# A change to a kernel

A Trainium2 kernel in raw Bass. Each change is traced through the code before it is run; then its result is given, and at the end why.

## The inputs

The reference program's inputs, by name, type and shape:

~~~text
x: float32 [16, 64, 512]
ctx_4096: float32 [16, 64, 512]
fside_Bx32xSxS2_0: float32 [16, 32, 64, 64]
mask_1x1xSxS2_ff0: float32 [1, 1, 64, 64]
mask_BxSxS2_bk0: bool [16, 64, 64]
L0_xattn_q_proj_w: float32 [4096, 512]
L0_xattn_k_proj_w: float32 [1024, 512]
L0_xattn_v_proj_w: float32 [1024, 512]
L0_xattn_o_proj_w: float32 [512, 4096]
L0_xattn_q_norm_w: float32 [128]
L0_xattn_k_norm_w: float32 [128]
L0_ffn_weight: float32 [512, 512]
L0_ffn_bias: float32 [512]
L0_ffn_gate_w: float32 [8, 512]
L0_ffn_in_channel_scale: float32 [8, 512]
L0_ffn_out_channel_scale: float32 [8, 512]
L1_xattn_Wq: float32 [512, 512]
L1_xattn_bq: float32 [512]
L1_xattn_Wk: float32 [512, 512]
L1_xattn_bk: float32 [512]
L1_ffn_W_base: float32 [512, 512]
L1_ffn_b_base: float32 [512]
L1_ffn_enc0: float32 [32, 512]
L1_ffn_enc1: float32 [8, 512]
L1_ffn_coefs0: float32 [3, 512, 32]
L1_ffn_coefs1: float32 [3, 512, 8]
L1_ffn_mask0: bool [3, 512, 32]
L1_ffn_mask1: bool [3, 512, 8]
L2_xattn_Wq: float32 [512, 4096]
L2_xattn_Wk: float32 [512, 4096]
L2_xattn_Wv: float32 [512, 4096]
L2_xattn_Wo: float32 [4096, 512]
L2_ffn_W_base: float32 [512, 512]
L2_ffn_b_base: float32 [512]
L2_ffn_W_gate: float32 [8, 512]
L2_ffn_W_thr: float32 [512]
L2_ffn_b_thr: float32 [1]
L2_ffn_A_w: float32 [8, 16, 512]
L2_ffn_B_w: float32 [8, 512, 16]
L3_xattn_Wq: float32 [512, 4096]
L3_xattn_Wk: float32 [512, 512]
L3_xattn_Wv: float32 [512, 512]
L3_xattn_Wo: float32 [4096, 512]
L3_ffn_W_base: float32 [512, 512]
L3_ffn_b_base: float32 [512]
L3_ffn_W_router: float32 [8, 512]
L3_ffn_A: float32 [8, 16, 512]
L3_ffn_B: float32 [8, 512, 16]
~~~

## The kernel

This version passes the check below. Parts that the changes do not touch are left out, as marked.

~~~python
import math
from contextlib import ExitStack
import concourse.bass as bass
from concourse import mybir
FP32 = mybir.dt.float32
FP16 = mybir.dt.float16
BF16 = mybir.dt.bfloat16
U8 = mybir.dt.uint8
U32 = mybir.dt.uint32
ALU = mybir.AluOpType
ACT = mybir.ActivationFunctionType
AX = mybir.AxisListType
RMAX = bass.bass_isa.ReduceOp.max
P = 128
B, S, D = 16, 64, 512
TOK = B * S
TILES = TOK // P
KC = D // P
HG = 4
# ... lines 20 to 28 left out
E8, R16 = 8, 16
# ... lines 30 to 35 left out
class Signal:
    def __init__(self, sem, base=0):
        self.sem, self.base = sem, base
    def by(self, value):
        if isinstance(value, int):
            value = max(value, 0)
        return self.sem, value + self.base
class Chain:
    def __init__(self, signal):
        self.own, self.sem, self.count, self.base, self.per = signal, signal.sem, 0, 0, 0
    def next(self, t=0):
        self.count += 1
        return self.own.by(at(t, self.per, self.base + self.count) if self.per else self.base + self.count)
# ... lines 49 to 61 left out
class Attention:
    CHAIN = {"dve": {0: 0, 2: 16, 3: 8}, "pool": {0: 17, 2: 13, 3: 10}}
    MOVED = UNITS - 6
    def __init__(self, k, layer, dram, before, before_count):
        self.k, self.layer, self.dram = k, layer, dram
        self.before, self.before_count = before, before_count
        self.tiles = {0: ["Q0", "Q1", "Q2", "Q3", "K0", "V0"],
                      2: [f"{w}{h}" for w in "QKV" for h in range(4)],
                      3: [f"Q{h}" for h in range(4)]}[layer]
        self.NT = len(self.tiles)
        self.per_slot = {6: [2, 2, 1, 1], 12: [3] * 4, 4: [1] * 4}[self.NT]
        self.pre = ["q", "k", "v"] if layer != 3 else ["k", "v", "q"]
        self.kinds = {0: ["o", "k", "q", "v"], 2: ["o", "q", "k", "v"], 3: ["o", "q"]}[layer]
        self.NP, self.NK = len(self.pre), len(self.kinds)
        self.moved = layer in (0, 2, 3)
        names = ["raw0", "raw1", "w_ss", "w_tot", "w_scale", "w_fac", "w_hi", "w_lo", "misc", "misc_read",
                 "proj", "proj_hi", "proj_lo", "scores", "biased", "top", "exped", "rinv", "probs",
                 "turned", "split_hi", "split_lo", "mixed", "mixed_hi", "mixed_lo", "outp", "xadd",
                 "stat", "rstd", "xn", "xt", "xt_hi", "xt_lo", "dve", "pool"]
        names += ["pt0", "pt1"] if self.moved else []
        names += {0: ["k_tot", "k_rs", "k_n", "k_nhi", "k_nlo", "q_tot", "q_rs"],
                  2: ["bias0", "bias1", "bias_sum", "masks"],
                  3: ["kv", "kv_hi", "kv_lo", "ctx_in", "ctx_hi", "ctx_lo", "kv_scale"]}[layer]
        self.misc_per = self.NK + (4 if layer == 0 else 0)
        slabs = self.NP + 7 * self.NK + 1
        totals = dict.fromkeys(("w_ss", "w_tot", "w_scale", "w_fac", "w_hi", "w_lo"), slabs)
        totals |= {"raw0": 16 * ((slabs + 1) // 2), "raw1": 16 * (slabs // 2)}
        totals |= dict.fromkeys(("stat", "rstd"), TILES if layer else 0)
        totals |= dict.fromkeys(("misc", "misc_read"), self.NP + 7 * self.misc_per + 1 + (4 if layer == 0 else 0))
        totals |= dict.fromkeys(("proj", "proj_hi", "proj_lo"), 16 * self.NT)
        totals |= dict.fromkeys(("xn", "xt", "xt_hi", "xt_lo"), TILES)
        totals |= dict.fromkeys(("scores", "top", "exped", "rinv", "probs", "split_hi", "split_lo",
                                 "mixed", "mixed_hi", "mixed_lo", "outp", "xadd"), UNITS)
        totals |= {"turned": UNITS - self.MOVED if self.moved else UNITS}
        totals |= {"pt0": 16 * ((self.MOVED + 1) // 2), "pt1": 16 * (self.MOVED // 2)} if self.moved else {}
        totals |= {"biased": 0 if layer == 3 else UNITS}
        self.s = k.signals(f"a{layer}", names, totals)
        self.own, self.ch = Chain(self.s["pool"]), Chain(self.s["dve"])
        self.misc_total = self.NP + 7 * self.misc_per + 1 + (4 if layer == 0 else 0)
        self.packed = layer != 2
        self.keys = S if layer == 0 else P
# ... lines 103 to 240 left out
    def xt(self, part, c, lo, n):
# ... lines 242 to 261 left out
    def sp(self, sp):
        k, s = self.k, self.s
        def bias(t, b):
# ... lines 265 to 304 left out
    def squares(self, act, kind, j, par, raw_count, free=None):
# ... lines 306 to 310 left out
        act.activation(junk, self.raw(j, kind), ACT.Square,
                       accum_out=self.k.w_ss[:, j % 2:j % 2 + 1]).then_inc(s["w_ss"].sem, 1)
# ... lines 313 to 320 left out
    def ctx_high(self, act, c):
# ... lines 322 to 324 left out
        act.activation(k.hid_ctx(0, c), k.ctx_in_view(c), ACT.Copy, scale=k.joint[:, 0:1]).then_inc(s["ctx_hi"].sem, 1)
    def act_step(self, act, t):
        if 2 <= t:
            self.turn_high(act, t - 2)
        if self.layer == 3 and 3 <= t < 3 + KC:
            self.ctx_high(act, t - 3)
    def turn_bank(self, t):
        return self.k.bank[4 + t % 2 if self.layer == 0 and t >= 4 else t % 2]
    def turn_high(self, act, t):
        k, s = self.k, self.s
        act.wait_ge(*s["xt"].by(t + 1))
        if self.layer == 3:
            act.activation(k.hid_lat(0, t), self.turn_bank(t)[:, :].rearrange("p (c b n) -> p c b n", c=KC, b=2),
                           ACT.Copy).then_inc(s["xt_hi"].sem, 1)
        else:
            act.activation(k.xt[:, 0, :, t * P:(t + 1) * P], self.turn_bank(t)[:, :].rearrange("p (c n) -> p c n", c=KC),
                           ACT.Copy).then_inc(s["xt_hi"].sem, 1)
    def act(self, act):
        k, s = self.k, self.s
        bank = k.bank
        if self.layer == 3:
            for m in range(32):
                act.wait_ge(*s["kv"].by(m + 1))
                act.activation(k.kv3(m, 0), bank[m % 2][:, :], ACT.Copy).then_inc(s["kv_hi"].sem, 1)
        def emit(t, events):
            for e in events:
# ... lines 351 to 372 left out
                elif e[0] in ("tile", "evict"):
# ... lines 374 to 381 left out
                    if self.layer == 0 and name == "K0":
# ... lines 383 to 388 left out
                        act.activation(k.kraw[:, :], src, ACT.Copy).then_inc(s["proj_hi"].sem, 1)
# ... lines 390 to 404 left out
                    act.activation(self.dest(name, part, 0), self.shaped(name, src), ACT.Copy).then_inc(s["proj_hi"].sem, 1)
# ... lines 406 to 410 left out
                elif e[0] == "scores":
# ... lines 412 to 417 left out
                    for h in range(HG):
                        cols = slice(h * self.keys, (h + 1) * self.keys)
                        if self.layer == 3:
                            qk = k.qk[:, self.group(t, b):self.group(t, b) + 1]
                            ins = act.activation(k.E[:, b % 2, cols], bank[2 + b % 2][:, cols], ACT.Exp,
                                                 bias=k.nmax2[:, b % 2, h:h + 1], scale=qk,
                                                 accum_out=k.rsum[:, b % 2, h:h + 1])
                        else:
                            ins = act.activation(k.E[:, b % 2, cols], k.Sm[:, b % 2, cols], ACT.Exp,
                                                 bias=k.nmax[:, b % 2, h:h + 1],
                                                 accum_out=k.rsum[:, b % 2, h:h + 1])
                    ins.then_inc(s["exped"].sem, 1)
                elif e[0] == "turn":
# ... lines 431 to 433 left out
                    act.activation(self.pt_dst(b, 0), bank[4][:, 0:self.keys * HG], ACT.Copy).then_inc(s["split_hi"].sem, 1)
# ... lines 435 to 440 left out
                elif e[0] == "mix":
# ... lines 442 to 444 left out
                    act.activation(self.mix_dst(b, 0), self.mix_src(), ACT.Copy).then_inc(s["mixed_hi"].sem, 1)
# ... lines 446 to 484 left out
    def turn(self, pe, t):
        k, s = self.k, self.s
        pe.wait_ge(*s["xn"].by(t + 1))
# ... lines 488 to 490 left out
        ins.then_inc(s["xt"].sem, 1)
    def pe(self, pe):
        k, s, bank = self.k, self.s, self.k.bank
# ... lines 494 to 660 left out
    def total(self, dve, j, count):
# ... lines 662 to 665 left out
    def low(self, dve, kind, j, par, count):
        dve.wait_ge(*self.s["w_hi"].by(count))
        dve.wait_ge(*self.s["w_fac"].by(count))
        dve.scalar_tensor_tensor(out=self.slab(kind, par, 1), in0=self.raw(j, kind),
                                 scalar=self.k.w_scale[:, j % 2:j % 2 + 1], in1=self.slab(kind, par, 0),
                                 op0=ALU.mult, op1=ALU.subtract).then_inc(self.s["w_lo"].sem, 1)
# ... lines 672 to 675 left out
    def norm(self, dve, t):
        k, s = self.k, self.s
        dve.wait_ge(*s["xt"].by(t - 1))
        dve.tensor_scalar(k.Sm[:, t % 2, :], k.x[:, t, :], k.mv[:, t, 0:1], k.rstd[:, t:t + 1],
                          ALU.subtract, ALU.mult).then_inc(s["xn"].sem, 1)
    def stat(self, dve, t):
        k, s, ch = self.k, self.s, self.ch
# ... lines 683 to 687 left out
        dve.tensor_scalar(k.var[:, t:t + 1], k.mv[:, t, 1:2], EPS, None, ALU.add).then_inc(s["stat"].sem, 1)
    def ctx_low(self, dve, c):
        k, s = self.k, self.s
        dve.wait_ge(*s["ctx_hi"].by(c + 1))
        dve.scalar_tensor_tensor(out=k.hid_ctx(1, c), in0=k.ctx_in_view(c), scalar=k.joint[:, 0:1], in1=k.hid_ctx(0, c),
                                 op0=ALU.mult, op1=ALU.subtract).then_inc(s["ctx_lo"].sem, 1)
    def dve_step(self, dve, t):
        if t < TILES:
            self.stat(dve, t)
        if 1 <= t <= TILES:
            dve.wait_ge(*self.s["rstd"].by(t))
# ... lines 699 to 706 left out
    def turn_low(self, dve, t):
        k, s = self.k, self.s
        dve.wait_ge(*s["xt_hi"].by(t + 1))
        if self.layer == 3:
            dve.tensor_tensor(k.hid_lat(1, t), self.turn_bank(t)[:, :].rearrange("p (c b n) -> p c b n", c=KC, b=2),
                              k.hid_lat(0, t), ALU.subtract).then_inc(s["xt_lo"].sem, 1)
        else:
            dve.tensor_tensor(k.xt[:, 1, :, t * P:(t + 1) * P], self.turn_bank(t)[:, :].rearrange("p (c n) -> p c n", c=KC),
                              k.xt[:, 0, :, t * P:(t + 1) * P], ALU.subtract).then_inc(s["xt_lo"].sem, 1)
    def dve(self, dve):
        k, s, bank = self.k, self.s, self.k.bank
        ch = self.ch
# ... lines 719 to 722 left out
        if self.layer == 2:
            dve.wait_ge(*s["xt"].by(TILES))
            dve.memset(k.Sm[:, :, :], -LARGE).then_inc(ch.sem, 1)
            dve.wait_ge(*ch.next())
        if self.layer == 3:
            for m in range(32):
                dve.wait_ge(*s["kv_hi"].by(m + 1))
                dve.tensor_tensor(k.kv3(m, 1), bank[m % 2][:, :], k.kv3(m, 0), ALU.subtract).then_inc(s["kv_lo"].sem, 1)
        def emit(t, events):
            par = parity(t)
            for e in events:
# ... lines 734 to 737 left out
                elif e[0] == "w_sum":
                    _, n, misc = e
                    self.total(dve, self.NP + n + self.NK * par, at(t, self.misc_per, self.NP + misc + 1))
# ... lines 741 to 744 left out
                elif e[0] in ("tile", "evict"):
# ... lines 746 to 750 left out
                    elif self.layer == 0 and name[0] == "V":
                        for q in range(2):
                            own = slice(q * S, (q + 1) * S)
                            ins = dve.tensor_tensor(k.V[own, 1, part, q, :], bank[m % 2][own, :], k.V[own, 0, part, q, :],
                                                    ALU.subtract)
                        ins.then_inc(s["proj_lo"].sem, 1)
                    else:
                        ins = dve.tensor_tensor(self.dest(name, part, 1), self.shaped(name, bank[m % 2][:, :]),
                                                self.dest(name, part, 0), ALU.subtract)
                        if self.layer == 0 and name[0] == "Q":
                            full, high, low = self.squared(int(name[1]))
                            ins = dve.tensor_tensor(low, full, high, ALU.subtract)
# ... lines 763 to 769 left out
                elif e[0] == "k_read":
                    _, misc, part = e
                    dve.wait_ge(*s["k_nhi"].by(at(t, 2, part + 1)))
                    dve.scalar_tensor_tensor(out=k.dest("K0", part, 1), in0=bank[7][:, :], scalar=k.wqk[:, 0:1],
                                             in1=k.dest("K0", part, 0), op0=ALU.mult,
                                             op1=ALU.subtract).then_inc(s["k_nlo"].sem, 1)
# ... lines 776 to 840 left out
                elif e[0] == "turn":
                    b = e[1]
                    dve.wait_ge(*s["split_hi"].by(at(t, 8, b + 1)))
                    dve.tensor_tensor(self.pt_dst(b, 1), bank[4][:, 0:self.keys * HG], self.pt_dst(b, 0),
                                      ALU.subtract).then_inc(s["split_lo"].sem, 1)
                elif e[0] == "split_lo":
                    b = e[1]
                    dve.wait_ge(*s["split_hi"].by(at(t, 8, b + 1)))
                    dve.tensor_tensor(self.split_dst(b, 1), k.E[:, b % 2, 0:self.keys * HG], self.split_dst(b, 0),
                                      ALU.subtract).then_inc(s["split_lo"].sem, 1)
                elif e[0] == "mix":
                    b = e[1]
                    dve.wait_ge(*s["mixed_hi"].by(at(t, 8, b + 1)))
                    dve.tensor_tensor(self.mix_dst(b, 1), self.mix_src(), self.mix_dst(b, 0),
                                      ALU.subtract).then_inc(s["mixed_lo"].sem, 1)
                elif e[0] == "out":
# ... lines 857 to 859 left out
                    dve.scalar_tensor_tensor(out=k.x[:, pair, :], in0=bank[6][:, :], scalar=k.osc[:, g:g + 1],
# ... lines 861 to 868 left out
    def scales(self, pool, kind, j, par, count, slab, t=0):
# ... lines 870 to 874 left out
        tot, sc = k.w_tot[:, i], k.w_scale[:, i]
# ... lines 876 to 878 left out
        tt(sc, tot, k.c_mhalf, ALU.pow, t)
        tt(sc, sc, k.c_cw, ALU.mult, t, s["w_scale"])
        tt(inv, tot, k.c_half, ALU.pow, t)
        pool.wait_ge(*s["w_scale"].by(slab))
        if kind == "o":
            tt(inv, inv, k.c_icw, ALU.mult, t)
            tt(k.tmp, inv, k.inv[2][:, 0:1] if self.layer == 3 else k.inv[2][:, kp], ALU.mult, t)
            tt(k.osc[:, kp], k.tmp, k.joint[:, 1:2] if self.layer == 3 else k.inv_c[:, 0:1], ALU.mult, t, fac)
        elif self.layer == 0 and kind in "qk":
            tt(inv, inv, k.c_icw, ALU.mult, t)
            if kind == "k":
                tt(k.tmp, sc, k.s_c[:, 0:1], ALU.mult, t)
                tt(k.tmp, k.tmp, k.tmp, ALU.mult, t)
            else:
                tt(k.tmp, sc, sc, ALU.mult, t)
            tt((k.eps_q if kind == "q" else k.eps_k)[:, kp], k.tmp, k.c_eps, ALU.mult, t, fac)
        elif self.layer == 2 and kind == "k":
            tt(inv, inv, k.c_icw, ALU.mult, t)
# ... lines 897 to 899 left out
        elif self.layer == 3 and kind == "q":
            tt(inv, inv, k.c_icw, ALU.mult, t)
# ... lines 902 to 905 left out
        else:
            tt(inv, inv, k.c_icw, ALU.mult, t, fac)
    def joint_scale(self, pool):
# ... lines 909 to 912 left out
        self.tt(pool, b, a, k.c_mhalf, ALU.pow)
        self.tt(pool, b, b, b, ALU.mult, 0, s["kv_scale"])
    def pool_step(self, pool, t):
        k, s = self.k, self.s
        if t % 2 == 0 and t // 2 < self.NP:
            j = t // 2
            pool.wait_ge(*s["w_lo"].by(j - 1))
            self.scales(pool, self.pre[j], j, 0, j + 1, j + 1)
        pool.wait_ge(*s["stat"].by(t + 1))
        r = k.rstd[:, t:t + 1]
        if self.layer == 3:
            self.tt(pool, r, k.var[:, t:t + 1], k.c_mhalf, ALU.pow)
            self.tt(pool, r, r, k.joint[:, 0:1], ALU.mult, 0, s["rstd"])
        else:
            self.tt(pool, r, k.var[:, t:t + 1], k.c_mhalf, ALU.pow, 0, s["rstd"])
    def pool(self, pool):
# ... lines 929 to 933 left out
        def emit(t, events):
            par = parity(t)
            for e in events:
                if e[0][:2] == "f_":
                    self.next.tail_pool(pool, e[0], e[1])
# ... lines 939 to 950 left out
                elif e[0] == "k_inv":
# ... lines 952 to 954 left out
                    tt(k.krs[:, :], k.ktot[:, :], k.c_mhalf.broadcast_to([P, 4]), ALU.pow, t, s["k_rs"])
# ... lines 956 to 959 left out
                elif e[0] == "q_sum":
                    _, misc, part = e
                    pool.wait_ge(*s["misc_read"].by(at(t, self.misc_per, self.NP + misc + 1)))
                    pool.wait_ge(*s["biased"].by(at(t, 8, 4 * part - 4)))
                    tt(k.rq[:, part, :], k.qtot2[:, :], k.c_mhalf.broadcast_to([P, 16]), ALU.pow, t)
                    tt(k.rq[:, part, :], k.rq[:, part, :], k.kscale[:, 0:1].broadcast_to([P, 16]), ALU.mult, t, s["q_rs"])
                elif e[0] == "scores" and self.layer == 2:
                    b = e[1]
                    i2, pair = b % 2, b % 8
                    pool.wait_ge(*(s["bias0"], s["bias1"])[i2].by(at(t, 64, 16 * (b // 2 + 1))))
                    bias = k.bias_in[:, i2, :].rearrange("p (h n) -> p h n", h=HG)
                    mask = k.mask2[:, pair:pair + 1, :].broadcast_to([P, HG, S])
                    tt(bias, bias, mask, ALU.add, t, s["bias_sum"])
                elif e[0] == "rinv":
                    b = e[1]
                    pool.wait_ge(*s["rinv"].by(at(t, 8, b + 1)))
                    E = k.E[:, b % 2, 0:HG * self.keys].rearrange("p (h n) -> p h n", h=HG)
                    r = k.rinv[:, b % 2, :].rearrange("p (h o) -> p h o", o=1).broadcast_to([P, HG, self.keys])
# ... lines 978 to 984 stand in the diff
        totals = {"stat": TILES, "rstd": TILES, "xn": TILES, "xt": TILES, "xt_s": TILES, "x": TILES, "xb": TILES}
        self.s = k.signals(name, self.NAMES + names, totals)
        self.ch, self.low_bank = Chain(self.s["dve"]), 0
    def stat(self, dve, t):
        k, s, ch = self.k, self.s, self.ch
        dve.wait_ge(*self.before.by(self.before_count + t))
        dve.bn_stats(k.bn[:, t, :], k.x[:, t, :]).then_inc(ch.sem, 1)
        dve.wait_ge(*ch.next())
        dve.bn_aggr(k.mv[:, t, :], k.bn[:, t, :]).then_inc(ch.sem, 1)
        dve.wait_ge(*ch.next())
        dve.tensor_scalar(k.var[:, t:t + 1], k.mv[:, t, 1:2], EPS, None, ALU.add).then_inc(s["stat"].sem, 1)
    def norm(self, dve, t):
        k, s = self.k, self.s
        dve.wait_ge(*s["rstd"].by(t + 1))
        dve.wait_ge(*s["xt"].by(t - 1))
        dve.tensor_scalar(self.xn[:, t % 2, :], k.x[:, t, :], k.mv[:, t, 0:1], k.rstd[:, t:t + 1],
                          ALU.subtract, ALU.mult).then_inc(s["xn"].sem, 1)
    def turn(self, pe, t):
        k, s = self.k, self.s
        pe.wait_ge(*s["xn"].by(t + 1))
        pe.wait_ge(*s["xt_s"].by(t - 1))
        for c in range(KC):
            ins = pe.transpose(k.bank[self.low_bank + t % 2][:, c * P:(c + 1) * P],
                               self.xn[:, t % 2, c * P:(c + 1) * P], k.ident[:, :])
        ins.then_inc(s["xt"].sem, 1)
    def keep_turned(self, act, t):
        k, s = self.k, self.s
        act.wait_ge(*s["xt"].by(t + 1))
        act.activation(self.xtf[:, :, t * P:(t + 1) * P], k.bank[self.low_bank + t % 2][:, :].rearrange("p (c n) -> p c n", c=KC),
                       ACT.Copy).then_inc(s["xt_s"].sem, 1)
    def inverse(self, pool, t):
        k, s = self.k, self.s
        pool.wait_ge(*s["stat"].by(t + 1))
        pool.tensor_tensor(k.rstd[:, t:t + 1], k.var[:, t:t + 1], k.c_mhalf, ALU.pow).then_inc(s["rstd"].sem, 1)
    def dve_step(self, dve, t):
        if t < TILES:
            self.stat(dve, t)
        if 1 <= t <= TILES:
            self.norm(dve, t - 1)
# ... lines 1024 to 1026 left out
    def act_step(self, act, t):
        if 2 <= t:
            self.keep_turned(act, t - 2)
    def pool_step(self, pool, t):
        self.inverse(pool, t)
def bc(col, n):
    return col.rearrange("p (m o) -> p m o", o=1).broadcast_to([col.shape[0], col.shape[-1], n])
class TailFFN(Front):
    TAIL = ["xb", "w_in", "lg", "lg_s", "top", "ex", "main"]
    def __init__(self, k, name, names, att, dram, columns, regions):
        super().__init__(k, name, self.TAIL + names, att.s["xadd"], UNITS - TILES + 1, dram)
        self.att, self.G, self.regions = att, columns, regions
        self.xtf = k.joint_parts[:, 0:2 * KC * TOK].bitcast(FP32).rearrange("p (c n) -> p c n", c=KC)
        if att.layer != 3:
            self.xtf = k.arena[:, 0:8192].rearrange("p (c n) -> p c n", c=KC)[:, :, 0:TOK]
        self.xn = self.take([2, D])
        self.narrow = self.take([KC, columns])
        self.lg = self.take([TILES, columns])
        self.bias = self.take([D])
    def take(self, shape):
        n = math.prod(shape)
        for r in self.regions:
            if r[2] - r[1] >= n:
                lo, r[1] = r[1], r[1] + n
                v = r[0][:, lo:lo + n]
                if len(shape) == 2:
                    return v.rearrange("p (a b) -> p a b", a=shape[0])
                if len(shape) == 3:
                    return v.rearrange("p (a b c) -> p a b c", a=shape[0], b=shape[1])
                return v
        raise ValueError(shape)
    def load_tail(self, sp):
        s, a = self.s, self.att
# ... lines 1060 to 1067 left out
    def tail_pool(self, pool, step, t):
        k, s = self.k, self.s
        if step == "f_stat":
            self.inverse(pool, t)
        elif step == "f_logit":
            if t == 0:
                pool.wait_ge(*s["w_in"].by(self.small_count()))
            pool.wait_ge(*s["xn"].by(t + 1))
            pool.tensor_tensor(k.x[:, t, :], k.x[:, t, :], self.bias[:, :], ALU.add).then_inc(s["xb"].sem, 1)
    def tail_act(self, act, step, t):
        k, s, bank = self.k, self.s, self.k.bank
        if step == "f_keep":
            self.keep_turned(act, t)
        elif step == "f_logit":
            act.wait_ge(*s["lg"].by(t + 1))
            act.activation(self.lg[:, t, :], bank[7][:, 0:self.G], ACT.Copy).then_inc(s["lg_s"].sem, 1)
    def tail_dve(self, dve, step, t):
        if step == "f_stat":
            self.stat(dve, t)
        elif step == "f_norm":
            self.norm(dve, t)
    def tail_pe(self, pe, step, t):
        k, s, bank = self.k, self.s, self.k.bank
        if step == "f_turn":
            if t == 0:
                pe.wait_ge(*self.att.s["proj_lo"].by(16 * self.att.NT))
            self.turn(pe, t)
        elif step == "f_logit":
            if t == 0:
                pe.wait_ge(*s["w_in"].by(self.small_count()))
                pe.wait_ge(*self.att.s["misc_read"].by(self.att.misc_total))
            pe.wait_ge(*s["xt_s"].by(t + 1))
            pe.wait_ge(*s["lg_s"].by(t))
            for c in range(KC):
                ins = pe.matmul(bank[7][:, 0:self.G], self.xtf[:, c, t * P:(t + 1) * P], self.narrow[:, c, :],
                                start=c == 0, stop=c == KC - 1)
# ... lines 1104 to 1116 stand in the diff
    def wide_loads(self):
        d = self.dram
        return [(self.w[:, :, :], d["w"]), (self.ics, d["ics"]), (self.ocs, d["ocs"])]
# ... lines 1120 to 1127 stand in the diff
        super().tail_dve(dve, step, t)
        if step == "f_stat" and 4 <= t <= 6:
            for c in {4: [0], 5: [1, 2], 6: [3]}[t]:
                self.sign(dve, c)
# ... lines 1132 to 1152 stand in the diff
        z, e, nm, sm = self.half(self.z, h), self.half(self.e, h), self.nm[:, four], self.sm[:, four]
        lg = self.lg[:, four, :]
        dve.wait_ge(*s["lg_s"].by(4 * h + 4))
        dve.tensor_reduce(nm, lg, AX.X, ALU.max, negate=True).then_inc(ch.sem, 1)
        dve.wait_ge(*ch.next())
        dve.tensor_tensor(z, lg, bc(nm, E8), ALU.add).then_inc(s["top"].sem, 1)
        dve.wait_ge(*s["ex"].by(h + 1))
        dve.tensor_reduce(nm, e, AX.X, ALU.add).then_inc(ch.sem, 1)
        dve.wait_ge(*ch.next())
        dve.reciprocal(sm, nm).then_inc(ch.sem, 1)
        dve.wait_ge(*ch.next())
        dve.tensor_tensor(e, e, bc(sm, E8), ALU.mult).then_inc(s["route"].sem, 1)
    def exps(self, act, h):
        s, cols = self.s, slice(32 * h, 32 * h + 32)
        act.wait_ge(*s["top"].by(h + 1))
        act.activation(self.e[:, cols], self.z[:, cols], ACT.Exp).then_inc(s["ex"].sem, 1)
    def turn_route(self, pe, h):
        k, s = self.k, self.s
        pe.wait_ge(*s["route"].by(h + 1))
        pe.wait_ge(*self.att.s["exped"].by(UNITS))
        for t in range(4 * h, 4 * h + 4):
            ins = pe.transpose(k.bank[2 + h][0:E8, (t % 4) * P:(t % 4 + 1) * P], self.e[:, t * E8:(t + 1) * E8],
                               k.ident[:, :])
        ins.then_inc(s["rt"].sem, 1)
    def keep(self, act, h):
        s = self.s
        act.wait_ge(*s["rt"].by(h + 1))
        act.activation(self.rt[:, h * 512:(h + 1) * 512], self.k.bank[2 + h][0:E8, :], ACT.Copy).then_inc(s["rt_s"].sem, 1)
    def out_bank(self, i):
        return self.k.bank[(6, 0)[i % 2]][:, :]
    def main_bank(self, i):
# ... lines 1184 to 1200 stand in the diff
            if i == 1:
# ... lines 1202 to 1215 stand in the diff
                self.next.dve_step(dve, j)
        self.next.dve_step(dve, TILES)
    def pe(self, pe):
        k, s, bank = self.k, self.s, self.k.bank
# ... lines 1220 to 1226 stand in the diff
                tok = slice(i * P, (i + 1) * P)
                pe.wait_ge(*s["rt_s"].by(i // 4 + 1))
                pe.wait_ge(*s["y"].by(i - 1))
                for c in range(KC):
# ... lines 1231 to 1248 stand in the diff
                        pe.wait_ge(*s["rt_s"].by(2))
                    self.next.pe_step(pe, j)
class NarrowAttention(Front):
    def __init__(self, k, ffn, dram):
        super().__init__(k, "x1", ["proj", "proj_s", "scores", "biased", "top", "ex", "rinv", "probs",
                                   "turned", "pt", "mixed"], ffn.s["x"], 1, dram)
        v = k.view
        self.ffn, self.low_bank, self.xn = ffn, 2, k.Sm
        self.xtf = k.arena[:, 0:8192].rearrange("p (c n) -> p c n", c=KC)[:, :, TOK:2 * TOK]
        self.K, self.Q = v(8192, [KC, TOK]), v(12288, [KC, TOK])
        self.ctx_t = k.joint_parts[:, 0:2 * KC * TOK].bitcast(FP32).rearrange("p (c n) -> p c n", c=KC)
        self.wk, self.wq = (k.raw[:, i, :].rearrange("p (c n) -> p c n", c=KC) for i in range(2))
        self.ctx = k.wo_f.rearrange("p (t n) -> p t n", t=TILES)
        self.b = k.small
    def sp(self, sp):
        d, s = self.dram, self.s
        sp.wait_ge(*self.ffn.att.s["xadd"].by(UNITS))
# ... lines 1266 to 1268 left out
    def pool(self, pool):
# ... lines 1270 to 1274 left out
        for t in range(TILES):
            self.next.pool_step(pool, t)
    def act(self, act):
        k, s, bank = self.k, self.s, self.k.bank
        def evac(m):
# ... lines 1280 to 1282 left out
            act.activation(dst[:, dc, hf * 512:(hf + 1) * 512], bank[4 + m % 2][:, :], ACT.Identity,
                           bias=self.b[:, col + dc:col + dc + 1]).then_inc(s["proj_s"].sem, 1)
        act.wait_ge(*s["w"].by(96))
        for m in range(16):
            evac(m)
            if m < 2:
                self.act_step(act, TILES + m)
        for j in range(2):
            act.wait_ge(*s["top"].by(j + 1))
            for h in range(4):
                cols = slice(h * P, (h + 1) * P)
                ins = act.activation(k.E[:, j, cols], k.Sm[:, j, cols], ACT.Exp, bias=k.nmax[:, j, h:h + 1],
                                     accum_out=k.rsum[:, j, h:h + 1])
            ins.then_inc(s["ex"].sem, 1)
        for j in range(2):
            act.wait_ge(*s["turned"].by(j + 1))
            act.activation(k.Sm[:, j, :], bank[4 + j][:, :], ACT.Copy).then_inc(s["pt"].sem, 1)
        for t in range(TILES + 2):
            self.next.act_step(act, t)
    def dve(self, dve):
        k, s, bank, ch = self.k, self.s, self.k.bank, self.ch
        self.next.merge_low(dve)
        for j in range(2):
            dve.wait_ge(*s["scores"].by(j + 1))
            Sm = k.Sm[:, j, :].rearrange("p (h n) -> p h n", h=HG)
            dve.scalar_tensor_tensor(out=Sm, in0=bank[6 + j][:, :].rearrange("p (h n) -> p h n", h=HG),
                                     scalar=1.0 / math.sqrt(D),
# ... lines 1310 to 1322 left out
    def pe(self, pe):
        k, s, bank = self.k, self.s, self.k.bank
        pe.wait_ge(*s["w"].by(96))
        pe.wait_ge(*self.ffn.s["y"].by(TILES))
        def project(m):
            w, src = (self.wk, self.ctx_t) if m < 8 else (self.wq, self.xtf)
# ... lines 1329 to 1338 left out
        pe.wait_ge(*s["xt_s"].by(TILES))
# ... lines 1340 to 1363 left out
class FourierFFN(Front):
    def __init__(self, k, x1, dram):
        super().__init__(k, "f1", ["masked", "ws", "g", "g_s", "delta", "merged", "xb", "main"], x1.s["x"], 1, dram)
        v = k.view
        self.x1, self.low_bank = x1, 2
        self.xn = v(16384, [2, D])
        self.xtf = k.arena[:, 0:8192].rearrange("p (c n) -> p c n", c=KC)[:, :, 0:TOK]
        self.w, self.f = v(18432, [KC, D]), v(22528, [KC, D])
        small = k.PT[:, :, :, :].rearrange("p a b n -> p (a b n)").bitcast(FP32)
        at = k.A[:, :, :, :].rearrange("p a b n -> p (a b n)").bitcast(FP32)
        self.co = small[:, 0:480].rearrange("p (c e r) -> p c e r", c=KC, e=3)
        self.mask = small[:, 480:600].bitcast(U8).rearrange("p (c e r) -> p c e r", c=KC, e=3)
        self.ws = small[:, 600:760].rearrange("p (c r) -> p c r", c=KC)
        self.g, self.enc = at[0:R40, 0:512], at[0:R40, 512:1024]
        self.bias = v(17408, [D])
    def sp(self, sp):
        d, s = self.dram, self.s
        sp.wait_ge(*self.x1.ffn.s["x"].by(TILES))
        for dst, src in ((self.co[:, :, :, :], d["co"]), (self.mask, d["mask"]), (self.f[:, :, :], d["f"]),
                         (self.enc, d["enc"]), (self.w[:, :, :], d["w"]),
                         (self.bias[:, :], d["bias"].partition_broadcast(P))):
# ... lines 1385 to 1388 left out
        s, ch = self.s, self.ch
# ... lines 1390 to 1396 left out
        k, s, bank = self.k, self.s, self.k.bank
# ... lines 1398 to 1413 left out
    def pool_step(self, pool, t):
        super().pool_step(pool, t)
        if t >= 2:
            self.add_bias(pool, t - 2)
    def add_bias(self, pool, t):
        k, s = self.k, self.s
        pool.wait_ge(*s["xn"].by(t + 1))
        pool.tensor_tensor(k.x[:, t, :], k.x[:, t, :], self.bias[:, :], ALU.add).then_inc(s["xb"].sem, 1)
    def pool(self, pool):
# ... lines 1423 to 1425 left out
        for t in range(TILES):
            self.follower.pool_step(pool, t)
    def act(self, act):
        for t in range(TILES + 2):
            if t // 2 < self.follower.NP:
                (self.follower.high_ahead if t % 2 else self.follower.squares_ahead)(act, t // 2)
            self.follower.act_step(act, t)
    def dve(self, dve):
        k, s, bank = self.k, self.s, self.k.bank
        for t in range(TILES):
            dve.wait_ge(*s["main"].by(t + 1))
# ... lines 1437 to 1446 left out
    def pe(self, pe):
        k, s, bank = self.k, self.s, self.k.bank
        pe.wait_ge(*s["merged"].by(1))
        for t in range(TILES):
            if t == 0:
                self.pe_step(pe, TILES)
            pe.wait_ge(*s["xt_s"].by(t + 1))
            pe.wait_ge(*s["x"].by(t - 1))
            for c in range(KC):
                ins = pe.matmul(bank[4 + t % 2][:, :], self.xtf[:, c, t * P:(t + 1) * P], self.w[:, c, :],
                                start=c == 0, stop=c == KC - 1)
            ins.then_inc(s["main"].sem, 1)
# ... lines 1459 to 1465 left out
class AdapterFFN(TailFFN):
    def __init__(self, k, layer, att, dram):
        n = P + (9 if layer == 2 else 8)
        regions = [[k.arena, 12288, 13312], [k.arena, 16384, 24576]] if layer == 2 else \
            [[k.arena, 12288, 16384], [k.joint_parts[:, 2 * KC * TOK:].bitcast(FP32), 0, 4096]]
        super().__init__(k, f"f{layer}", ["hw", "ht", "ht_s"] + (["iota", "out"] if layer == 3 else []), att, dram, n, regions)
        self.layer = layer
        self.deep = 3 if layer == 2 else 5
        self.w = self.take([KC, D])
        self.bm = self.take([D])
        self.hw, self.ht = self.take([TILES, P]), self.take([2, P])
        self.z9, self.e9, self.z, self.e, self.g2, self.m8, self.oh = (self.take([72]) for _ in range(7))
        self.idx, self.idf = self.take([64]), self.take([64])
        self.nm, self.sm, self.thr, self.p1, self.p2 = (self.take([8]) for _ in range(5))
        self.bthr, self.iota = self.take([1]), self.take([8])
    def small_loads(self):
        d = self.dram
        out = [(self.narrow[:, :, :], d["narrow"]), (self.bias[:, :], d["bias"].partition_broadcast(P)),
# ... lines 1484 to 1489 left out
    def sp(self, sp):
        d, s = self.dram, self.s
        if self.follower:
            sp.wait_ge(*self.att.s["mixed"].by(UNITS))
# ... lines 1494 to 1499 left out
    def pool(self, pool):
        if self.layer == 3:
            for e in range(E8):
                ins = pool.memset(self.iota[:, e:e + 1], float(e))
            ins.then_inc(self.s["iota"].sem, 1)
        if self.follower:
            self.follower.joint_scale(pool)
            for t in range(TILES):
                self.follower.pool_step(pool, t)
    def act(self, act):
        k, s, bank = self.k, self.s, self.k.bank
# ... lines 1511 to 1516 left out
        for t in range(TILES):
# ... lines 1518 to 1520 left out
            act.wait_ge(*s["main"].by(t - 1))
            act.activation(self.ht[:, t % 2, :], self.turn_bank(t), ACT.Copy).then_inc(s["ht_s"].sem, 1)
# ... lines 1523 to 1529 left out
    def gates2(self, dve, ch):
        k, s = self.k, self.s
        lg = self.lg[:, :, P:P + 9]
        col = lg[:, :, 8:9].rearrange("p t o -> p (t o)")
        z9, thr = self.z9[:, 0:8], self.thr[:, :]
        dve.wait_ge(*s["lg_s"].by(TILES))
# ... lines 1536 to 1548 left out
        dve.tensor_tensor(e3, e3, bc(thr, 8), ALU.subtract).then_inc(ch.sem, 1)
# ... lines 1550 to 1564 left out
    def gates3(self, dve, ch):
# ... lines 1566 to 1568 left out
        dve.wait_ge(*s["lg_s"].by(TILES))
        dve.tensor_copy(self.z9[:, 0:64].rearrange("p (t e) -> p t e", e=8), self.lg[:, :, P:P + 8]).then_inc(ch.sem, 1)
# ... lines 1571 to 1580 left out
        dve.tensor_tensor(self.z[:, 0:8], col(m3, 1), col(m3, 0), ALU.subtract).then_inc(s["top"].sem, 1)
# ... lines 1582 to 1607 left out
    def dve(self, dve):
        k, s, ch = self.k, self.s, self.ch
# ... lines 1610 to 1616 left out
        for t in range(TILES):
            dve.wait_ge(*s["main"].by(t + 1))
            dve.wait_ge(*s["xb"].by(t + 1))
            dve.tensor_tensor(k.x[:, t, :], k.x[:, t, :], self.main_bank(t), ALU.add).then_inc(s["x"].sem, 1)
# ... lines 1621 to 1630 left out
    def main_bank(self, t):
        return self.k.bank[2 + t % self.deep][:, :]
    def turn_bank(self, t):
        return self.k.bank[(5 if self.follower else 0) + t % 2][:, 0:P]
    def base(self, pe, t):
# ... lines 1636 to 1643 left out
        pe.wait_ge(*s["xt_s"].by(t + 1))
# ... lines 1645 to 1651 left out
    def pe(self, pe):
        k, s, bank = self.k, self.s, self.k.bank
# ... lines 1654 to 1659 left out
        pe.wait_ge(*s["xt_s"].by(TILES))
        turn(0)
        turn(1)
        for t in range(TILES):
            pe.wait_ge(*s["ht_s"].by(t + 1))
            pe.matmul(self.main_bank(t), self.ht[:, t % 2, :], self.bm[:, :], start=False, stop=True).then_inc(s["main"].sem, 1)
# ... lines 1666 to 1676 left out
class Setup:
    def __init__(self, k, dram, first):
        self.k, self.dram, self.first = k, dram, first
        names = ["x0", "x1", "c0", "c1", "c2", "c3", "norms", "mask", "fill", "sq", "csum", "cmax", "factor",
                 "c_hi", "c_lo", "wq", "wsum", "wfac", "pool", "dve", "stat", "rstd"]
        self.s = k.signals("s", names, {})
        self.ctx_t = k.view(4096, [KC, TOK])
        self.csq = k.wo_t[:, 2048:4096].bitcast(BF16).rearrange("p (c n) -> p c n", c=KC)
# ... lines 1685 to 1693 left out
    def act(self, act):
# ... lines 1695 to 1699 left out
        def squares(c):
            act.wait_ge(*s[f"c{c}"].by(16))
            act.activation(self.csq[:, c, :], self.ctx_t[:, c, :], ACT.Square).then_inc(s["sq"].sem, 1)
# ... lines 1703 to 1722 left out
        elif step in ("s_ct", "s_ct_hi"):
# ... lines 1724 to 1727 left out
    def step_dve(self, dve, step, n):
# ... lines 1729 to 1737 left out
        elif step in ("s_ct", "s_ct_lo"):
            for c in range(KC):
                dve.wait_ge(*s["c_hi"].by(KC * n + c + 1))
                dve.scalar_tensor_tensor(out=self.part(k.ct[:, 1, c, :], n), in0=self.part(self.ctx_t[:, c, :], n),
                                         scalar=k.s_c[:, 0:1], in1=self.part(k.ct[:, 0, c, :], n),
                                         op0=ALU.mult, op1=ALU.subtract).then_inc(s["c_lo"].sem, 1)
# ... lines 1744 to 1763 left out
    def stats_sum(self, dve, ch, h):
# ... lines 1765 to 1770 left out
        dve.tensor_scalar(k.var[:, 4 * h:4 * h + 4], k.mv[:, 4 * h:4 * h + 4, 1:2].rearrange("p t o -> p (t o)"),
                          EPS, None, ALU.add).then_inc(s["stat"].sem, 1)
    def dve(self, dve):
        k, s, a0 = self.k, self.s, self.first
        ch = Chain(s["dve"])
# ... lines 1776 to 1789 left out
        dve.wait_ge(*s["rstd"].by(1))
# ... lines 1791 to 1812 left out
        dve.wait_ge(*s["rstd"].by(2))
        dve.wait_ge(*s["mask"].by(32))
        dve.wait_ge(*s["wfac"].by(1))
    def pe(self, pe):
# ... lines 1817 to 1819 left out
        pe.matmul(k.bank[6][:, 0:1], k.ones[:, :], k.peak[:, 2:3], start=True, stop=True).then_inc(s["wsum"].sem, 1)
# ... lines 1821 to 1832 left out
    def pool(self, pool):
        k, s, a0 = self.k, self.s, self.first
        ch = Chain(s["pool"])
# ... lines 1836 to 1852 left out
        def rstd(h):
            own = slice(4 * h, 4 * h + 4)
            pool.wait_ge(*s["stat"].by(h + 1))
            pool.tensor_tensor(k.rstd[:, own], k.var[:, own], k.c_mhalf.broadcast_to([P, 4]), ALU.pow)\
                .then_inc(s["rstd"].sem, 1)
# ... lines 1858 to 1864 left out
        pool.tensor_tensor(k.kscale[:, 0:1], k.kscale[:, 0:1], k.consts[:, 9:10], ALU.mult).then_inc(s["wfac"].sem, 1)
        pool.wait_ge(*s["cmax"].by(1))
        tt(k.s_c[:, 0:1], k.rows[:, 0:1], k.c_mhalf, ALU.pow)
        pool.tensor_tensor(k.s_c[:, 0:1], k.s_c[:, 0:1], k.consts[:, 6:7], ALU.mult).then_inc(s["factor"].sem, 1)
# ... lines 1869 to 1872 left out
class Kernel:
    def __init__(self, nc, ctx):
        self.nc, self.ctx, self.shared = nc, ctx, {}
        def sb(name, shape, dt=FP32):
            return ctx.enter_context(nc.sbuf_tensor("m_" + name, shape, dt))
        self.x = sb("x", [P, TILES, D])
        self.joint_parts = sb("input_parts", [P, 2 * 2 * KC * TOK], FP16)
        self.xt = self.joint_parts[:, 0:2 * KC * TOK].rearrange("p (i c n) -> p i c n", i=2, c=KC)
# ... lines 1881 to 1902 left out
        self.xn, self.xtf = self.view(0, [TILES, D]), self.view(4096, [KC, TOK])
# ... lines 1904 to 1911 left out
        self.ident, self.ones = sb("ident", [P, P]), sb("ones", [P, P])
        self.ones_b = sb("ones_b", [P, P], BF16)
        self.consts, self.small = sb("consts", [P, 16]), sb("small", [P, 16])
        c = lambda i: self.consts[:, i:i + 1]
        self.c_mhalf, self.c_half, self.c_cw, self.c_icw, self.c_eps, self.c_scale = (c(i) for i in range(6))
# ... lines 1917 to 1919 left out
        self.qk, self.osc, self.eps_q, self.eps_k = (for_all(n, 2) for n in ("qk", "osc", "eps_q", "eps_k"))
# ... lines 1921 to 1927 left out
        self.var, self.rstd = for_all("var", 8), for_all("rstd", 8)
        self.bank = [ctx.enter_context(nc.psum_tensor(f"bank{i}", [P, 512], FP32)) for i in range(8)]
# ... lines 1930 to 1962 left out
    def ln_stats(self, dve, ch, s):
# ... lines 1964 to 1971 left out
        dve.tensor_scalar(self.var[:, :], self.mv[:, :, 1:2].rearrange("p t o -> p (t o)"), EPS, None, ALU.add)\
           .then_inc(s["stat"].sem, 1)
    def softmax8(self, dve, ch, s, lg, f):
        z3 = f.z[:, 0:64].rearrange("p (t e) -> p t e", e=E8)
        e3 = f.e[:, 0:64].rearrange("p (t e) -> p t e", e=E8)
        dve.tensor_reduce(f.nm[:, :], lg, AX.X, ALU.max, negate=True).then_inc(ch.sem, 1)
        dve.wait_ge(*ch.next())
        dve.tensor_tensor(z3, lg, bc(f.nm[:, :], E8), ALU.add).then_inc(s["top"].sem, 1)
# ... lines 1980 to 1984 left out
def build(nc, d, out):
    with ExitStack() as ctx:
# ... lines 1987 to 1989 left out
        a0.before, a0.setup = setup.s["c_lo"], setup
        f0 = BinaryFFN(k, a0, d["f0"])
# ... lines 1992 to 1999 left out
        a0.next, a2.next, a3.next = f0, f2, f3
        f0.next, x1.next = x1, f1
# ... lines 2002 to 2099 left out
~~~

## The check

Each version is built for the chip and then run in the instruction-level simulator with its race detector on. The run must end, and the outputs must be finite and agree with the reference within bounds. A version can fail by a data race, a semaphore race, a deadlock, NaN or inf, wrong values, a read of memory that it has not written, or a refusal by the build. The simulator fills memory that was never written with NaN and refuses most reads of bytes that still belong to an earlier tile.

## Change 1, to the kernel above

~~~diff
--- before.py
+++ after.py
@@ -978,7 +978,7 @@
                     tt(E, E, r, ALU.mult, t, s["probs"])
         self.periods(pool, emit, self.own, self.CHAIN["pool"][self.layer])
 class Front:
-    NAMES = ["stat", "rstd", "xn", "xt", "xt_s", "dve", "pool", "act", "w", "x"]
+    NAMES = ["stat", "rstd", "xn", "xt", "xt_s", "dve", "pool", "w", "x"]
     def __init__(self, k, name, names, before, before_count, dram):
         self.k, self.dram, self.before, self.before_count = k, dram, before, before_count
         self.follower = self.next = None
@@ -1104,13 +1104,16 @@
             ins.then_inc(s["lg"].sem, 1)
 class BinaryFFN(TailFFN):
     def __init__(self, k, att, dram):
-        super().__init__(k, "f0", ["sign", "route", "rt", "rt_s", "insc", "outsc", "out_s", "y"], att, dram, E8,
+        super().__init__(k, "f0", ["sign", "route", "rt", "rt_s", "insc", "outsc", "out_s", "y", "y_hi", "y_lo", "norm"], att, dram, E8,
                          [[k.arena, 12288, 24576]])
-        self.w, self.lt = self.take([KC, D]), self.take([KC, D])
+        self.w, self.lt = self.take([KC, D]), self.take([D])
+        self.signs = self.take([2 * D]).bitcast(FP16).rearrange("p (c n) -> p c n", c=KC)
         self.ics, self.ocs = self.take([D])[0:E8], self.take([D])[0:E8]
         self.rt = self.take([TOK])[0:E8]
         self.z, self.e, self.nm, self.sm = self.take([64]), self.take([64]), self.take([8]), self.take([8])
-        self.yt, self.osc = self.take([2, KC, P]), self.take([2, D])
+        self.y = self.xn.rearrange("p a (c n) -> p a c n", c=KC)
+        self.parts = self.take([3 * D]).bitcast(FP16).rearrange("p (a i c n) -> p a i c n", a=3, i=2, c=KC)
+        self.osc, self.sc = self.take([2, D]), self.take([4])
     def small_loads(self):
         d = self.dram
         return [(self.narrow[:, :, :], d["gate"]), (self.bias[:, :], d["bias"].partition_broadcast(P))]
@@ -1120,8 +1123,26 @@
     def sp(self, sp):
         pass
     def pool(self, pool):
-        for t in range(TILES):
-            self.next.pool_step(pool, t)
+        s = self.s
+        for i in range(TILES + 2):
+            if i < TILES:
+                pool.wait_ge(*s["y_hi"].by(i + 1))
+                pool.tensor_tensor(self.parts[:, i % 3, 1], self.y[:, i % 2], self.parts[:, i % 3, 0],
+                                   ALU.subtract).then_inc(s["y_lo"].sem, 1)
+            if i >= 2:
+                self.next.pool_step(pool, i - 2)
+    def tail_pool(self, pool, step, t):
+        super().tail_pool(pool, step, t)
+        k, s = self.k, self.s
+        if step == "f_logit" and t == 5:
+            total, up, down = self.sc[:, 0:1], self.sc[:, 1:2], self.sc[:, 2:3]
+            pool.wait_ge(*s["lg_s"].by(5))
+            pool.tensor_tensor(up, total, k.c_mhalf, ALU.pow).then_inc(s["pool"].sem, 1)
+            pool.wait_ge(*s["pool"].by(1))
+            pool.tensor_tensor(up, up, k.c_cw, ALU.mult).then_inc(s["norm"].sem, 1)
+            pool.tensor_tensor(down, total, k.c_half, ALU.pow).then_inc(s["pool"].sem, 1)
+            pool.wait_ge(*s["pool"].by(2))
+            pool.tensor_tensor(down, down, k.c_icw, ALU.mult).then_inc(s["norm"].sem, 1)
     def half(self, v, h):
         return v[:, 32 * h:32 * h + 32].rearrange("p (t e) -> p t e", e=E8)
     def tail_dve(self, dve, step, t):
@@ -1132,21 +1153,35 @@
         elif step == "f_gate":
             self.route(dve, t)
     def tail_act(self, act, step, t):
+        k, s = self.k, self.s
+        if step == "f_logit" and t == 4:
+            act.wait_ge(*s["lg"].by(5))
+            act.activation(self.sc[:, 0:1], k.bank[7][:, E8:E8 + 1], ACT.Identity, bias=k.consts[:, 10:11])
         super().tail_act(act, step, t)
+        if step == "f_logit" and t == 3:
+            act.wait_ge(*s["w"].by(48))
+            act.activation(self.osc[0:E8, 0, :], self.ics, ACT.Square,
+                           accum_out=self.sc[0:E8, 3:4]).then_inc(s["norm"].sem, 1)
         if step == "f_gate":
             self.exps(act, t)
         elif step == "f_route":
             self.keep(act, t)
     def tail_pe(self, pe, step, t):
+        k, s = self.k, self.s
+        if step == "f_logit" and t == 4:
+            pe.wait_ge(*s["norm"].by(1))
+            pe.wait_ge(*s["lg_s"].by(t))
+            pe.matmul(k.bank[7][:, E8:E8 + 1], k.ones[0:E8, :], self.sc[0:E8, 3:4], start=True, stop=True)
         super().tail_pe(pe, step, t)
         if step == "f_route":
             self.turn_route(pe, t)
     def sign(self, dve, c):
         s, ch = self.s, self.ch
         dve.wait_ge(*s["w"].by(48))
-        dve.tensor_scalar(self.lt[:, c, :], self.w[:, c, :], 0.0, None, ALU.is_lt).then_inc(ch.sem, 1)
-        dve.wait_ge(*ch.next())
-        dve.scalar_tensor_tensor(out=self.w[:, c, :], in0=self.w[:, c, :], scalar=0.0, in1=self.lt[:, c, :],
+        dve.wait_ge(*s["sign"].by(c))
+        dve.tensor_scalar(self.lt, self.w[:, c, :], 0.0, None, ALU.is_lt).then_inc(ch.sem, 1)
+        dve.wait_ge(*ch.next())
+        dve.scalar_tensor_tensor(out=self.signs[:, c, :], in0=self.w[:, c, :], scalar=0.0, in1=self.lt,
                                  op0=ALU.is_gt, op1=ALU.subtract).then_inc(s["sign"].sem, 1)
     def route(self, dve, h):
         s, ch, four = self.s, self.ch, slice(4 * h, 4 * h + 4)
@@ -1184,17 +1219,22 @@
         return self.k.bank[(7, 1)[i % 2]][:, :]
     def act(self, act):
         s = self.s
-        for i in range(TILES):
+        for i in range(TILES + 2):
             if i == 1:
                 self.exps(act, 1)
             if i == 2:
                 self.keep(act, 1)
-            act.wait_ge(*s["outsc"].by(i + 1))
-            act.wait_ge(*s["x"].by(i - 1))
-            act.activation(self.osc[:, i % 2, :], self.out_bank(i), ACT.Copy).then_inc(s["out_s"].sem, 1)
-            if i >= 3:
-                self.next.act_step(act, i - 1)
-        self.next.act_step(act, TILES - 1)
+            if i < TILES:
+                act.wait_ge(*s["y"].by(i + 1))
+                act.wait_ge(*s["main"].by(i - 2))
+                act.activation(self.parts[:, i % 3, 0], self.y[:, i % 2], ACT.Copy).then_inc(s["y_hi"].sem, 1)
+            if 1 <= i <= TILES:
+                j = i - 1
+                act.wait_ge(*s["outsc"].by(j + 1))
+                act.wait_ge(*s["x"].by(j - 1))
+                act.activation(self.osc[:, j % 2, :], self.out_bank(j), ACT.Copy).then_inc(s["out_s"].sem, 1)
+            if i >= 4:
+                self.next.act_step(act, i - 2)
     def dve(self, dve):
         k, s, bank, ch = self.k, self.s, self.k.bank, self.ch
         for i in range(TILES + 2):
@@ -1202,14 +1242,18 @@
                 self.route(dve, 1)
             if i < TILES:
                 dve.wait_ge(*s["insc"].by(i + 1))
-                dve.wait_ge(*s["main"].by(i - 1))
-                dve.tensor_tensor(self.yt[:, i % 2], self.xtf[:, :, i * P:(i + 1) * P],
-                                  bank[4 + i % 2][:, :].rearrange("p (c n) -> p c n", c=KC), ALU.mult).then_inc(s["y"].sem, 1)
+                if i == 0:
+                    dve.wait_ge(*s["norm"].by(3))
+                dve.wait_ge(*s["y_lo"].by(i - 1))
+                dve.scalar_tensor_tensor(out=self.y[:, i % 2], in0=bank[4 + i % 2][:, :].rearrange("p (c n) -> p c n", c=KC),
+                                         scalar=self.sc[:, 1:2], in1=self.xtf[:, :, i * P:(i + 1) * P],
+                                         op0=ALU.mult, op1=ALU.mult).then_inc(s["y"].sem, 1)
             if i >= 2:
                 j = i - 2
                 dve.wait_ge(*s["main"].by(j + 1))
                 dve.wait_ge(*s["out_s"].by(j + 1))
-                dve.tensor_tensor(self.osc[:, j % 2, :], self.main_bank(j), self.osc[:, j % 2, :], ALU.mult).then_inc(ch.sem, 1)
+                dve.scalar_tensor_tensor(out=self.osc[:, j % 2, :], in0=self.main_bank(j), scalar=self.sc[:, 2:3],
+                                         in1=self.osc[:, j % 2, :], op0=ALU.mult, op1=ALU.mult).then_inc(ch.sem, 1)
                 dve.wait_ge(*ch.next())
                 dve.wait_ge(*s["xb"].by(j + 1))
                 dve.tensor_tensor(k.x[:, j, :], k.x[:, j, :], self.osc[:, j % 2, :], ALU.add).then_inc(s["x"].sem, 1)
@@ -1220,7 +1264,7 @@
         pe.wait_ge(*self.att.s["xadd"].by(UNITS))
         pe.wait_ge(*s["w"].by(48))
         pe.wait_ge(*s["sign"].by(KC))
-        for i in range(TILES + 1):
+        for i in range(TILES + 2):
             if i == 3:
                 self.turn_route(pe, 1)
             if i < TILES:
@@ -1231,18 +1275,21 @@
                     ins = pe.matmul(bank[4 + i % 2][:, c * P:(c + 1) * P], self.ics[:, c * P:(c + 1) * P], self.rt[:, tok],
                                     start=True, stop=True)
                 ins.then_inc(s["insc"].sem, 1)
-                pe.wait_ge(*s["out_s"].by(i - 1))
-                if i == 0:
+            if 1 <= i <= TILES:
+                j = i - 1
+                pe.wait_ge(*s["out_s"].by(j - 1))
+                if j == 0:
                     pe.wait_ge(*s["xt_s"].by(TILES))
                     pe.wait_ge(*s["lg_s"].by(TILES))
-                pe.matmul(self.out_bank(i), self.rt[:, tok], self.ocs, start=True, stop=True).then_inc(s["outsc"].sem, 1)
-            if i >= 1:
-                j = i - 1
-                pe.wait_ge(*s["y"].by(j + 1))
+                pe.matmul(self.out_bank(j), self.rt[:, j * P:(j + 1) * P], self.ocs, start=True, stop=True).then_inc(s["outsc"].sem, 1)
+            if i >= 2:
+                j = i - 2
+                pe.wait_ge(*s["y_lo"].by(j + 1))
                 pe.wait_ge(*s["x"].by(j - 1))
                 for c in range(KC):
-                    ins = pe.matmul(self.main_bank(j), self.yt[:, j % 2, c, :], self.w[:, c, :],
-                                    start=c == 0, stop=c == KC - 1)
+                    pe.matmul(self.main_bank(j), self.parts[:, j % 3, 0, c, :], self.signs[:, c, :], start=c == 0, stop=False)
+                    ins = pe.matmul(self.main_bank(j), self.parts[:, j % 3, 1, c, :], self.signs[:, c, :],
+                                    start=False, stop=c == KC - 1)
                 ins.then_inc(s["main"].sem, 1)
                 if j >= 2:
                     if j == 2:
~~~

### Trace

1. The hunks, in order.
- `Front.NAMES`: the name `"act"` goes.
- `BinaryFFN.__init__`: signals `y_hi`, `y_lo`, `norm`; `lt` shrinks to `[D]`; new `signs` (FP16), `parts` (FP16, three slots), `sc`; `y` aliases `self.xn`; `yt` goes.
- `pool`: writes `parts[:, i % 3, 1]`, increments `y_lo`; `next.pool_step` lags by two. New `tail_pool` writes `sc[:, 1:2]`, `sc[:, 2:3]`, increments `pool`, `norm`.
- `tail_act`: reads `bank[7][:, 8:9]` into `sc[:, 0:1]`; a Square writes `osc[0:8, 0, :]` and `sc[0:8, 3:4]`.
- `tail_pe`: one matmul into `bank[7][:, 8:9]`.
- `sign`: one `lt`, output to `signs`, wait on `sign`.
- `act`, `dve`, `pe`: ten trips; `y`, `parts`, `osc`, banks 4/5, 6/0, 7/1.

2. Space and names. The region holds 24576 − 12288 = 12288 words. Takes: `xn` 1024, `narrow` 32, `lg` 64, `bias` 512 (1632); `w` 2048, `lt` 512, `signs` 1024, `ics` 512, `ocs` 512, `rt` 1024, `z, e, nm, sm` 144, `parts` 1536, `osc` 1024, `sc` 4 (8340). The total of 9972 fits. `parts` is 3072 FP16 = 3·2·4·128, and `signs` is 2048 = 4·512. No printed line uses `s["act"]`. Three new signal names against one name removed; `k.signals` is left out, as is the filling of `k.consts[:, 10:11]`.

3. The sum of squares. ACT at t = 3 runs the Square behind `w.by(48)` and increments `norm` to 1. PE at t = 4 waits `norm.by(1)` and `lg_s.by(4)`, so the copy of tile 3 out of bank 7 has ended. The matmul has lhsT `[8, 128]`, rhs `[8, 1]`, output `[128, 1]`, all FP32. It carries no increment. Does `lg.by(5)` cover it? The Trainium skill, "TensorE: Matmul & The Clock Gate", states that matmuls start and end in program order, so the increment on the last logit matmul covers it. That group's `start=True` clears written-bits, not data, so column 8 survives and is only read.

4. The Identity activation into `sc[:, 0:1]` has no `then_inc`. Its readers wait `lg_s.by(5)`, posted by the next ACT instruction, the copy into `lg[:, 4, :]`. Does that later increment order the earlier write? ScalarE's queue is a strict FIFO and the increment sits on an engine instruction, fired on its completion; the reader is another engine, Pool. No page states completion order for ScalarE outright. The `Exp` loops close a group the same way with `ins.then_inc`, which is support, not proof. A small risk stays open here. PE's logit matmul at t = 5 waits `lg_s.by(5)` through the same increment.

5. `tail_pool` at t = 5. Sequence: pow into `up` (pool = 1), wait 1, multiply (norm = 2), pow into `down` (pool = 2), wait 2, multiply (norm = 3). Each read after write has its wait. `dve.wait_ge(*s["norm"].by(3))` needs all three increments, so it is unambiguous. `norm.by(1)` cannot be met by Pool, since Pool's increments follow `lg_s` 5, which follows PE's wait. No other printed line of `BinaryFFN` increments `s["pool"]`.

6. `sign`. For c = 1, `sign.by(1)` holds the rewrite of `lt` until the subtract of c = 0 has read it; likewise c = 2, 3 in order 0, 1, 2, 3. PE waits `sign.by(KC)` before reading `signs`. The values −1, 0, 1 are exact in FP16.

7. `y` aliases `xn`: is the first write ordered after the transposes that read `xn`? Slot 0 was last read by `turn` of tile 6, slot 1 by tile 7. DVE at i = 0 waits `insc.by(1)`, posted by matmuls in `pe`. The old `pe` waited `xt_s.by(TILES)` at i = 0, so every `f_turn` was already issued earlier in PE's stream, otherwise it would have hung. Transposes are matmuls and end in order, so `insc` ≥ 1 implies they finished. For the read of `xtf` tile i: the wait `xt_s.by(TILES)` moves to PE trip 1, after `insc` of tile 1. Tile 1 of `xtf` is still covered: `rt_s.by(1)` follows `route`, which follows `lg_s.by(4)`, whose matmuls waited `xt_s` up to 4. Tiles 2 onward follow the moved wait.

8. Slots of `y` and `parts`. DVE i = 2 rewrites `y[:, 0]` behind `y_lo.by(1)`; that Pool instruction waited `y_hi.by(1)`, so both readers of tile 0 are done. At i = 7, `y_lo.by(6)` covers tile 5. ACT i = 3 rewrites `parts[:, 0, 0]` behind `main.by(1)`, tile 0's group. At i = 7, slot 1, `main.by(5)` covers tile 4. Pool's write of `parts[:, i % 3, 1]` follows `y_hi.by(i + 1)`, hence the same `main` count. PE's `y_lo.by(j + 1)` covers both halves.

9. `osc` and banks. The Square's junk in `osc[0:8, 0, :]` is overwritten at ACT i = 1 behind `outsc.by(1)`, from PE, which waited `norm.by(1)` earlier. Slot reuse keeps `x.by(j - 1)`. `out_bank(j)` keeps `out_s.by(j - 1)`; bank 6 at j = 0 follows `xadd.by(UNITS)`. `main_bank(0)` is bank 7, written at trip 2 after `lg_s.by(TILES)` at trip 1. Banks 4/5 keep `y.by(i - 1)`. The eight-matmul group starts once and stops on the last.

10. Cycles. PE trip i needs y(i−2), out_s(i−3), y_lo(i−2), x(i−4), by tile. ACT trip i needs y(i), main(i−3), outsc(i−1), x(i−3). DVE trip i needs insc(i), y_lo(i−2), main(i−2), out_s(i−2). Pool trip i needs y_hi(i), then `stat` of tile i−2, from DVE trip i; `next.dve_step(j)` needs `rstd` of tile j−1, from Pool trip j+1, one trip earlier. Routing: DVE i = 1 `route(1)` needs `ex` 2 from ACT i = 1, whose trip 0 needs only y(0). ACT i = 2 `keep(1)` needs `turn_route` at the head of PE trip 3. PE trips 0–2 need `y_lo` 1 (Pool trip 0, behind `y_hi` 1 from ACT trip 0) and `out_s.by(0)`, so they finish; `out_s.by(1)` at trip 3 came from ACT trip 1. `pe_step(j)` runs at PE trip j + 2 and `act_step(j)` at ACT trip j + 2, steps 2 to 7 as before; the body of `pe_step` is left out. Trips 8 and 9 end with counts 8. In the tail, PE t = 4 waits on ACT t = 3, which needs `w` 48; the placement of those loads is left out, and `sign` already waits on them near t = 4.

11. Values. `up` = cw/√T, `down` = √T·icw; their product is 1 if `c_icw` inverts `c_cw`, as `scales` uses them. Routed input scales are bounded by √T, so `y` is at most about cw times a normalised value; the size of cw is left out. Operands: one PSUM input per DVE instruction, Pool touches SBUF only, all start at partition 0.

12. Weighing. Every slot reuse closes on a printed wait and no cycle appears. The riskiest new access is Pool's read of `sc[:, 0:1]`, closed by `pool.wait_ge(*s["lg_s"].by(5))` on the following ACT instruction; next come the tail ordering and FP16 range, which rest on unprinted lines. The version is expected to pass.

Verdict before the run: it passes the check (chance of passing: 70 in 100).

### Result

The version passed the check. It also gave the right result on a Trainium2 chip.

## Why change 1 passed

A near version failed with a data race:

~~~text
RaceCondition: Single-core race (core 0)
WRITE(m_arena) without proper synchronization with prior op READ(m_arena) which is DVE instruction #973, but this WRITE is only synchronized with DVE instructions through #972.
Prior Instruction I-5112 : DVE TensorScalarPtr wait:S[f0_dve]>=14 out=[dt.float16@m_arena_set+33472:[[49152, 128], [1, 512]]] in=[dt.float32@m_arena_set+14432:[[24576, 128], [1, 512]], 0, dt.float32@m_arena_set+15968:[[24576, 128], [1, 512]]] op0=AluOpType.is_gt reverse0=False op1=AluOpType.subtract reverse1=False apply_transpose=False is_tensor_scalar_addr=False is_scalar_tensor_tensor=True is_tensor_tensor_scan=False negate_second_output=False  update:S[f0_sign]++1
[cut]
~~~

From that version to this one:

~~~diff
--- before.py
+++ after.py
@@ -1179,4 +1179,5 @@
         s, ch = self.s, self.ch
         dve.wait_ge(*s["w"].by(48))
+        dve.wait_ge(*s["sign"].by(c))
         dve.tensor_scalar(self.lt, self.w[:, c, :], 0.0, None, ALU.is_lt).then_inc(ch.sem, 1)
         dve.wait_ge(*ch.next())
~~~

The change shrinks `lt` from `[KC, D]` to one `[D]` buffer that all four calls of `sign` share. Before, each chunk had its own `self.lt[:, c, :]`, so no part of `lt` was rewritten. Now the `is_lt` of chunk c overwrites bytes that the `is_gt`/`subtract` of chunk c − 1 reads, on the same engine. The wait `ch.next()` orders only the write before its own read.

`dve.wait_ge(*s["sign"].by(c))` closes the gap: the reader posts `sign`, so the count is c once chunk c − 1 has been read, for c = 1, 2, 3.

The near version lacks that line. The message's prior instruction, I-5112, is that reader, with `update:S[f0_sign]++1`. Its input at 15968 is `lt`: 12288 + 1632 = 13920 is `w`, and 13920 + 2048 = 15968. Its input at 14432 = 13920 + 512 is chunk 1, so the write, cut from the message, is likely the `is_lt` of chunk 2, issued directly afterwards at t = 5.

The rule comes from the message: on DVE a write needs proper synchronization behind an earlier read of the same bytes even on one engine, and this one was synchronized only through #972, while the read is #973. The Trainium skill, "VectorE: DVE Perf Modes", measures stale data for same-engine read-after-write only; no chip run of the near version is shown.

The trace in hindsight. The forecast was right. Step 6 decided it: it closed the rewrite of `lt` with `sign.by(c)`, the line whose absence failed the near version, though step 12 ranked Pool's read of `sc[:, 0:1]` as riskier. The doubt left open in step 4 is settled for the check: the later `lg_s` increment was accepted as covering the Identity write, and the chip run gave the right result, which does not prove completion order on ScalarE. Steps 2, 10 and 11 rested on left-out lines (`k.signals`, `k.consts[:, 10:11]`, `pe_step`, the `w` loads, the size of cw); step 7 inferred the place of `f_turn` from the old code. The pass settles these for the test's inputs.

To carry over. When per-chunk scratch is shrunk to one buffer that a single engine such as DVE reuses in raw Bass, check that each rewrite comes behind a wait that covers the previous chunk's reader, or an explicit drain; the race detector does not accept program order on that engine.
